# A change to a kernel

A Trainium2 kernel in raw Bass. Each change is traced through the code before it is run; then its result is given, and at the end why.

## The inputs

The reference program's inputs, by name, type and shape:

~~~text
x: float32 [4, 512, 512]
ctx_512: float32 [4, 512, 128]
mask_SxS2_bk1: bool [512, 512]
mask_BxS2_bf0: bool [4, 512]
L0_xattn_Wq: float32 [128, 128]
L0_xattn_bq: float32 [128]
L0_xattn_Wk: float32 [128, 128]
L0_xattn_bk: float32 [128]
L0_ffn_router_w: float32 [512, 8]
L0_ffn_gate_up_w: float32 [8, 512, 512]
L0_ffn_down_w: float32 [8, 256, 512]
L0_ffn_shared_gate_w: float32 [512, 256]
L0_ffn_shared_up_w: float32 [512, 256]
L0_ffn_shared_down_w: float32 [256, 512]
~~~

## The kernel

This version passes the check below. Parts that the changes do not touch are left out, as marked.

~~~python
import numpy as np
import concourse.bass as bass
from concourse import mybir
from contextlib import ExitStack
P = 128
B, S, D, H = 4, 512, 512, 128
T = B * S
TILES = T // P
RT = S // P
# ... lines 10 to 16 stand in the diff
SCALING = float(H) ** -0.5
BIG = 3e38
MASKED = -1e30
# ... lines 20 to 27 stand in the diff
    out_t = out.rearrange("(t p) d -> t p d", p=P)
    xn_dram = nc.dram_tensor("xn_rows", (T, D), f32, kind="Internal").ap()
    xn_t = xn_dram.rearrange("(t p) d -> t p d", p=P)
    stack = ExitStack()
    with stack:
        def sb(name, shape, dt=f32):
            return stack.enter_context(nc.sbuf_tensor(name, shape, dt))
        def sem(name):
# ... lines 36 to 67 stand in the diff
        mv2 = sb("mv2", [P, SLOTS, 2])
        ve1 = sb("ve1", [P, SLOTS])
        ve2 = sb("ve2", [P, SLOTS])
        rstd1 = sb("rstd1", [P, SLOTS])
        rstd2 = sb("rstd2", [P, SLOTS])
# ... lines 73 to 87 stand in the diff
        jscatter = sb("jscatter", [P, ROUTED], i32)
        gidx = sb("gidx", [P, SLOTS, 1], i32)
# ... lines 90 to 92 left out
        def old(name_, shape):
            n = int(np.prod(shape[1:]))
            at, spare[0] = spare[0], spare[0] + n
            letters = "abc"[:len(shape) - 1]
# ... lines 97 to 130 stand in the diff
        hole = sb("hole", [P, ROUTED])
        jf = sb("jf", [P, ROUTED])
        bank = [stack.enter_context(nc.psum_tensor(f"bank{i}", [P, 512], f32)) for i in range(8)]
        ps_score = bank[0:2]
        ps_xnT = bank[2:4]
        ps_logit = bank[4]
# ... lines 137 to 152 stand in the diff
        wT_ps, wT_ready, ctxT_ps, ctxT_ready, proj_ps, proj_ready = (
            sem("wT_ps"), sem("wT_ready"), sem("ctxT_ps"), sem("ctxT_ready"), sem("proj_ps"), sem("proj_ready"))
        bq_ready = sem("bq_ready")
        q_ready, score_ps, xstat, bn1_s, bn2_s, ve1_s, ve2_s = (
            sem("q_ready"), sem("score_ps"), sem("xstat"), sem("bn1_s"), sem("bn2_s"), sem("ve1_s"), sem("ve2_s"))
        rstd1_s, rstd2_s, pen_s, raw_s, max_s, nbias_s, exp_s, rinv_s, x2_s, mv2_s, xn_s = (
# ... lines 159 to 167 stand in the diff
        consts_s, prob_s, G_s, R_s, OB_s = sem("consts_s"), sem("prob_s"), sem("G_s"), sem("R_s"), sem("OB_s")
        rsum_s, rsraw_s = sem("rsum_s"), sem("rsraw_s")
        gidx_s, sidx_s = sem("gidx_s"), sem("sidx_s")
        pool_step, dve_step = sem("pool_step"), sem("dve_step")
        first_table = sem("first_table")
        block = stack.enter_context(nc.Block())
        def shift(q, r, by):
            return q + (r + by) // SLOTS, (r + by) % SLOTS
        def before(engine, value):
            if not isinstance(value, int):
                value = engine.snap(engine.to_reg(value))
                engine.wait_ge(c_pool, 1)
            return value
        def num(q, r):
            return SLOTS * q + r
# ... lines 183 to 201 stand in the diff
                sp.dma_start(out_t[t], x2[:, r, :]).then_inc(st_x2[r], 16)
                if not last:
# ... lines 204 to 214 stand in the diff
                    sp.wait_ge(st_x2[r], 16 * B)
                else:
                    sp.wait_ge(y_s, n - SLOTS + 1)
                    sp.wait_ge(jxT_ps, n - SLOTS + 1)
                sp.wait_ge(st_xn[r], 16 * B)
                sp.dma_start(xg[:, r, :], xn_t[n]).then_inc(ld_xg[r], 16)
                sp.dma_start(x2[:, r, :], out_t[n]).then_inc(ld_x2[r], 16)
            def shared_store(q, r):
                n = num(q, r)
                sp.wait_ge(y_s, n + 1)
# ... lines 225 to 236 stand in the diff
            def then(ins):
                steps[0] += 1
# ... lines 239 to 244 left out
            g.memset(ones[:], 1.0)
            g.memset(mhalf[:], -0.5).then_inc(c_pool, 1)
# ... lines 247 to 256 stand in the diff
            pool.wait_ge(pen_ready0, 2)
            def penalty(q, r):
                if not (isinstance(q, int) and q == 0):
                    pool.wait_ge(max_s, before(pool, num(q, r) - SLOTS + 1))
                g.tensor_tensor(pen[:, r, :], mask_pen[:, r, :], kpad_pen[:, q, :], ALU.add).then_inc(pen_s, 1)
            def inv_std(q, r, stat_s, mv, ve, ve_s, rstd, rstd_s):
                t = num(q, r)
                pool.wait_ge(stat_s, before(pool, t + 1))
# ... lines 265 to 270 stand in the diff
                    inv_std(nq, nr, xstat, mv1, ve1, ve1_s, rstd1, rstd1_s)
                    penalty(nq, nr)
# ... lines 273 to 280 stand in the diff
            with pool.Fori(1, B - 1) as b:
                for r in range(RT):
# ... lines 283 to 292 left out
            iota(idx8, [[0, TILES], [-1, E]], E, 0).then_inc(first_table, 1)
# ... lines 294 to 296 left out
            iota(iota1[:], [[1, P]], 1, 0)
            iota(pidx[:], [[0, 1]], T + 1, 1)
            then(g.memset(triangle[:], 1.0))
            g.affine_select(out=triangle[:], in_=triangle[:], compare_op=ALU.is_gt, fill=0.0, base=0,
                            pattern=[[1, P]], channel_multiplier=-1).then_inc(consts_s, 1)
            pool.wait_ge(G_s, 1)
            pool.wait_ge(prob_s, 1)
            then(g.tensor_tensor(R[:, :, 0], G[:, :, 0:ROUTED], G[:, :, 1:NG], ALU.subtract))
            then(g.tensor_tensor(R[:, :, 1], R[:, :, 0],
                                 prob[:].rearrange("p k t -> p (k t)").unsqueeze(2).to_broadcast([P, K * TILES, ROUTED]),
                                 ALU.mult))
            g.tensor_tensor(R[:, :, 0], R[:, :, 0],
                            tok1[:].rearrange("p k t -> p (k t)").unsqueeze(2).to_broadcast([P, K * TILES, ROUTED]),
                            ALU.mult).then_inc(R_s, 1)
            pool.wait_ge(table_s, 1)
            def gather(q, r):
                n = num(q, r)
                pool.wait_ge(jxT_ps, before(pool, n - SLOTS + 1))
                g.tensor_copy(gidx[:, r, :], jgather[:, bass.ds(n - TILES, 1)]).then_inc(gidx_s, 1)
                pool.wait_ge(gidx_s, before(pool, n - TILES + 1))
                g.indirect_dma_start(
                    out=xg[:, r, :], out_offset=None, in_=xn_dram,
                    in_offset=bass.IndirectOffsetOnAxis(ap=gidx[:, r, :], axis=0),
                    bounds_check=T - 1).then_inc(gt_xg[r], 16)
            def scatter(q, r, after_scatter=True):
                n = num(q, r)
                g.tensor_copy(sidx[:, r, :], jscatter[:, bass.ds(n - TILES, 1)]).then_inc(sidx_s, 1)
                pool.wait_ge(sidx_s, before(pool, n - TILES + 1))
                pool.wait_ge(y_s, before(pool, n + 1))
                if after_scatter:
                    pq, pr = shift(q, r, -1)
                    pool.wait_ge(add_y[pr], before(pool, 16 * (pq - J0 + 1)))
                g.indirect_dma_start(
                    out=out, out_offset=bass.IndirectOffsetOnAxis(ap=sidx[:, r, :], axis=0),
                    in_=y[:, r, :], in_offset=None, bounds_check=T + P - 1, compute_op=ALU.add).then_inc(add_y[r], 16)
            for r in range(SLOTS):
                gather(J0, r)
            for r in range(SLOTS):
                pool.wait_ge(st_y[r], 16 * J0)
# ... lines 336 to 350 left out
            for r in range(SLOTS):
                pool.wait_ge(add_y[r], 16 * (QL + (1 if r < ROUTED % SLOTS else 0)))
        @block.scalar
        def _(act):
            a = nc.scalar
            act.dma_start(mask_in[:], mask.rearrange("(r p) s -> p r s", p=P)).then_inc(ld_mask, 16)
            act.dma_start(kpad_in[:].rearrange("p b s -> p (b s)"),
                          kpad.rearrange("b s -> (b s)").partition_broadcast(P)).then_inc(ld_mask, 16)
            act.wait_ge(ld_small, 64)
            a.mul(bqk[:, 0:1], bqk[:, 0:1], SCALING).then_inc(bq_ready, 1)
            act.wait_ge(wT_ps, 1)
            a.copy(wqkT[:].rearrange("p w o -> p (w o)"), ps_proj[0][:, 0:2 * H]).then_inc(wT_ready, 1)
            act.wait_ge(bq_ready, 1)
            for b in range(B):
                act.wait_ge(ctxT_ps, b + 1)
                a.copy(ctxT[:, b % 2, :], ps_ctxT[:]).then_inc(ctxT_ready, 1)
# ... lines 367 to 370 left out
            def q_copy(q, r):
# ... lines 372 to 374 left out
                a.copy(q_tile[:, r, :], qT[:, bass.ds(P * t, P)]).then_inc(q_ready, 1)
            def expo(q, r):
                t = num(q, r)
                act.wait_ge(nbias_s, t + 1)
                a.activation(sc[:, r, :], sc[:, r, :], ACT.Exp, bias=nbias[:, r:r + 1], scale=rstd1[:, r:r + 1],
                             accum_out=rowsum[:, r:r + 1]).then_inc(exp_s, 1)
            def xnT_copy(q, r):
# ... lines 382 to 387 stand in the diff
                if not early(tq):
# ... lines 389 to 398 stand in the diff
                for d in range(RT):
                    step(*shift(b, LAG, d))
            for t in range(TILES - LAG, TILES):
                step(t // RT, t % RT, drop_q=True)
            xnT_copy(B - 1, RT - 2)
# ... lines 404 to 490 stand in the diff
                if not (isinstance(q, int) and q == 0):
                    dve.wait_ge(st_xn[r], 16 * q)
                    dve.wait_ge(xnT_ps, t - SLOTS + 1)
# ... lines 494 to 509 stand in the diff
                for d in range(RT):
# ... lines 511 to 518 stand in the diff
                steps[0] += 1
                ins.then_inc(dve_step, 1)
# ... lines 521 to 523 left out
            def choose():
                dve.wait_ge(first_table, 1)
                dve.wait_ge(lg_s, 1)
                src = lg[:]
                for k in range(K):
# ... lines 529 to 533 left out
                    if k == 0:
                        then(v.scalar_tensor_tensor(lg2, oh[:, 0], -BIG, lg[:], ALU.mult, ALU.add))
                        src = lg2
                v.tensor_scalar(top[:], top[:], -88.0, BIG, ALU.max, ALU.min).then_inc(top_s, 1)
                v.tensor_tensor(ohs[:], oh[:, 0], oh[:, 1], ALU.add).then_inc(oh_s, 1)
            def count():
# ... lines 540 to 543 left out
                v.reciprocal(prob[:], prob[:]).then_inc(prob_s, 1)
# ... lines 545 to 566 left out
            def job_of_choice():
                then(v.tensor_tensor(G, wide(slots, [P, K * TILES, NG]),
                                     a128[:].unsqueeze(1).to_broadcast([P, K * TILES, NG]), ALU.is_ge))
                v.tensor_reduce(acol[:], G[:, :, 1:NG], X, ALU.add).then_inc(G_s, 1)
                dve.wait_ge(G_s, 1)
                then(v.scalar_tensor_tensor(bcol[:], acol[:], -float(P), slots, ALU.mult, ALU.add))
            def row_of_choice(half):
                c0, c1 = half * TILES, (half + 1) * TILES
                v.tensor_tensor(OB[:, c0:c1], iota1[:].unsqueeze(1).to_broadcast([P, TILES, P]),
                                wide(bcol[:, c0:c1], [P, TILES, P]), ALU.is_equal).then_inc(OB_s, 1)
            def job_experts():
                then(v.tensor_scalar(ntile[:, 0], ntile[:, 3], float(P), 1.0, ALU.mult, ALU.add))
# ... lines 579 to 585 stand in the diff
                v.tensor_scalar(jgather[:], amap[:, 0], -1.0, 0.0, ALU.add, ALU.max)
# ... lines 587 to 605 stand in the diff
                if isinstance(q, int) and 0 < q <= J0:
                    dve.wait_ge(st_y[r], 16 * q)
                elif not isinstance(q, int) or q > J0:
                    dve.wait_ge(add_y[r], 16 * (q - J0))
                if shared:
                    dve.wait_ge(ld_x2[r], 16 * (q + 1))
# ... lines 612 to 624 stand in the diff
            count()
            job_step(0, 3, shared=True)
# ... lines 627 to 630 left out
            row_of_choice(0)
            job_step(1, 2, shared=True)
# ... lines 633 to 657 stand in the diff
            tn = nc.tensor
            pe.wait_ge(c_pool, 1)
            pe.wait_ge(ld_small, 64)
            for w in range(2):
                last = tn.transpose(ps_proj[0][:, w * H:(w + 1) * H], wqk[:, w, :], ident[:])
            last.then_inc(wT_ps, 1)
            pe.wait_ge(ld_ctx, 16)
            for b in range(B):
                if b:
                    pe.wait_ge(ctxT_ready, b)
                for r in range(RT):
                    last = tn.transpose(ps_ctxT[:, r * P:(r + 1) * P], ctx_in[:, b * RT + r, :], ident[:])
                last.then_inc(ctxT_ps, 1)
# ... lines 671 to 673 left out
                for w in range(2):
                    if b:
                        pe.wait_ge(proj_ready, 2 * b - 1 + w)
                    tn.matmul(ps_proj[w][:], wqkT[:, w, :], ctxT[:, b % 2, :], start=True, stop=True).then_inc(proj_ps, 1)
            pe.wait_ge(proj_ready, 2 * B)
            pe.wait_ge(ld_rw, 16)
            def scores(q, r):
                t = num(q, r)
                pe.wait_ge(q_ready, t + 1)
                if not (isinstance(q, int) and num(q, r) < 2):
                    pe.wait_ge(raw_s, t - 1)
                tn.matmul(ps_score[r % 2][:], q_tile[:, r, :], kT[:, bass.ds(S * q, S)], start=True,
                          stop=True).then_inc(score_ps, 1)
            def xn_transpose(q, r):
# ... lines 688 to 691 left out
                for k in range(KC):
                    last = tn.transpose(ps_xnT[r % 2][:, k * P:(k + 1) * P], xn[:, r, k * P:(k + 1) * P], ident[:])
                last.then_inc(xnT_ps, 1)
            def logits(q, r):
                t = num(q, r)
                pe.wait_ge(xnT_ready, t + 1)
                for k in range(KC):
                    last = tn.matmul(ps_logit[:, bass.ds(E * t, E)], xT[:, r % 2, k, :], rw[:, k, :],
                                     start=(k == 0), stop=(k == KC - 1))
                last.then_inc(logit_ps, 1)
            def step(q, r, last=False):
                if not last:
                    scores(*shift(q, r, 1))
                pq, pr = shift(q, r, -2)
# ... lines 706 to 719 left out
            def x_transpose(q, r):
                n = num(q, r)
                if isinstance(q, int) and q < J0:
# ... lines 723 to 760 stand in the diff
                if not early(pq):
                    h_transpose(pq, pr)
                gate_up(q, r)
                if not last:
                    x_transpose(*shift(q, r, 1))
                if not early(pq):
                    down(pq, pr)
# ... lines 768 to 774 stand in the diff
            pe.wait_ge(oh_s, 1)
            tn.matmul(ps_rank[:, 0:TILES * E], triangle[:], ohs[:].rearrange("p t e -> p (t e)"), start=True, stop=True)
# ... lines 777 to 782 left out
            for i in range(K * TILES):
                last = tn.matmul(ps_map[:, 0:2 * ROUTED], OB[:, i, :], R[:, i].rearrange("p a j -> p (a j)"),
                                 start=(i == 0), stop=(i == K * TILES - 1))
            last.then_inc(map_ps, 1)
# ... lines 787 to 794 stand in the diff
                    job_step(q, r)
            for r in range(JOBS % SLOTS):
# ... lines 797 to 800 left out
        'L0_xattn_bk', 'L0_ffn_router_w', 'L0_ffn_gate_up_w', 'L0_ffn_down_w', 'L0_ffn_shared_gate_w',
        'L0_ffn_shared_up_w', 'L0_ffn_shared_down_w']
# ... lines 803 to 809 stand in the diff
        arrays[f"in_{name}"] = a
        args.append(nc.dram_tensor(f"in_{name}", a.shape, mybir.dt.from_np(a.dtype), kind="ExternalInput").ap())
# ... lines 812 to 815 left out
~~~

## The check

Each version is built for the chip and then run in the instruction-level simulator with its race detector on. The run must end, and the outputs must be finite and agree with the reference within bounds. A version can fail by a data race, a semaphore race, a deadlock, NaN or inf, wrong values, a read of memory that it has not written, or a refusal by the build. The simulator fills memory that was never written with NaN and refuses most reads of bytes that still belong to an earlier tile.

## Change 1, to the kernel above

~~~diff
--- before.py
+++ after.py
@@ -10,7 +10,9 @@
 KC = D // P
 E, K, I = 8, 2, 256
 IC = I // P
-SHARED = E
+SHARED = 0
+LATE = E // 2 + 2
+CH = 2
 ROUTED = (K * T + E * (P - 1)) // P
 JOBS = TILES + ROUTED
 EPS = 1e-5
@@ -20,8 +22,10 @@
 LAG = 2
 HEAD = RT + LAG
 LOOP_END = B - 1
+SCRATCH = 2048
 SLOTS = 4
 def build(nc, x, ctx, mask, kpad, wq, bq, wk, bk, router_w, gate_up_w, down_w, sg_w, su_w, sd_w, out):
+    f32r = mybir.dt.float32r
     f32, bf16, i32, u8 = mybir.dt.float32, mybir.dt.bfloat16, mybir.dt.int32, mybir.dt.uint8
     ALU, ACT, X = mybir.AluOpType, mybir.ActivationFunctionType, mybir.AxisListType.X
     x_t = x.rearrange("b (r p) d -> (b r) p d", p=P)
@@ -36,32 +40,53 @@
             return stack.enter_context(nc.semaphore(name))
         def sems(name, n=SLOTS):
             return [sem(f"{name}{i}") for i in range(n)]
-        gu = sb("gu", [P, E + 1, KC, 2 * I])
-        dn = sb("dn", [P, E + 1, IC, D])
+        LN = E + 1 - LATE
+        under = ExitStack()
+        def u(name, shape, dt=f32):
+            return under.enter_context(nc.sbuf_tensor(name, shape, dt))
+        u("gu_hi_head", [P, LATE, KC, 2 * I])
+        qkT = u("qkT", [P, 2 * T])
+        ctx_in = u("ctx_in", [P, TILES, H])
+        u("dn_hi_head", [P, LATE, IC, D])
+        ctxT = u("ctxT", [P, 2, S])
+        mask_in = u("mask_in", [P, RT, S], u8)
+        kpad_in = u("kpad_in", [P, B, S], u8)
+        q_tile = u("q_tile", [P, SLOTS, P])
+        u("dn_hi_rest", [P, LN * IC * D - 2 * S - (RT + B) * S // 4 - SLOTS * P])
+        u("gu_lo_head", [P, LATE, KC, 2 * I], bf16)
+        pens = u("pens", [P, RT + B + SLOTS, S], bf16)
+        u("dn_lo_head", [P, LATE, IC, D], bf16)
+        wqk = u("wqk", [P, 2, H])
+        wqkT = u("wqkT", [P, 2, H])
+        oh = u("oh", [P, K, TILES, E])
+        ohs = u("ohs", [P, TILES, E])
+        triangle = u("triangle", [P, P])
+        iota1 = u("iota1", [P, P])
+        u("dn_lo_rest", [P, LN * IC * D - 8 * H - 2 * K * TILES * E - 2 * TILES * E - 4 * P], bf16)
+        xT = u("xT", [P, 2, KC, P])
+        xn = u("xn", [P, SLOTS, D])
+        under.close()
+        gu_hi = sb("gu_hi", [P, E + 1, KC, 2 * I], f32r)
+        dn_hi = sb("dn_hi", [P, E + 1, IC, D], f32r)
+        gu_lo = sb("gu_lo", [P, E + 1, KC, 2 * I], bf16)
+        dn_lo = sb("dn_lo", [P, E + 1, IC, D], bf16)
+        x_hi = sb("x_hi", [P, 2, KC, P], f32r)
+        x_lo = sb("x_lo", [P, 2, KC, P], f32r)
+        h_lo = sb("h_lo", [P, 2, IC, P], f32r)
+        x_bf = sb("x_bf", [P, 2, KC, P], bf16)
+        mask_pen = pens[:, 0:RT]
+        kpad_pen = pens[:, RT:RT + B]
+        pen = pens[:, RT + B:]
+        qT = qkT[:, 0:T]
+        kT = qkT[:, T:2 * T]
+        stage = sb("stage", [P, 3, CH, D])
         rw = sb("rw", [P, KC, E])
-        wqk = sb("wqk", [P, 2, H])
-        wqkT = sb("wqkT", [P, 2, H])
         bqk = sb("bqk", [P, 2])
         ident = sb("ident", [P, P])
         ones = sb("ones", [P, P])
-        triangle = sb("triangle", [P, P])
-        ctx_all = sb("ctx_all", [P, TILES * H + 2 * S])
-        ctx_in = ctx_all[:, 0:TILES * H].rearrange("p (t h) -> p t h", h=H)
-        ctxT = ctx_all[:, TILES * H:].rearrange("p (a s) -> p a s", a=2)
-        qkT = sb("qkT", [P, 2 * T])
-        qT = qkT[:, 0:T]
-        kT = qkT[:, T:2 * T]
-        q_tile = sb("q_tile", [P, SLOTS, P])
-        mask_in = sb("mask_in", [P, RT, S], u8)
-        kpad_in = sb("kpad_in", [P, B, S], u8)
-        pens = sb("pens", [P, RT + B + SLOTS, S], bf16)
-        mask_pen = pens[:, 0:RT]
-        kpad_pen = pens[:, RT:RT + B]
-        pen = pens[:, RT + B:]
         xin = sb("xin", [P, SLOTS, D])
         sc = sb("sc", [P, SLOTS, S])
         x2 = sb("x2", [P, SLOTS, D])
-        xn = sb("xn", [P, SLOTS, D])
         bn1 = sb("bn1", [P, SLOTS, 6])
         mv1 = sb("mv1", [P, SLOTS, 2])
         bn2 = sb("bn2", [P, SLOTS, 6])
@@ -73,15 +98,13 @@
         rowmax = sb("rowmax", [P, SLOTS])
         nbias = sb("nbias", [P, SLOTS])
         rowsum = sb("rowsum", [P, SLOTS])
-        rsraw = sb("rsraw", [P, SLOTS])
         rinv = sb("rinv", [P, SLOTS])
         mhalf = sb("mhalf", [P, 1])
         xg = sc
-        xT = sb("xT", [P, 2, KC, P])
-        sg = sb("sg", [P, 2, I])
+        y = xin
         h = sb("h", [P, 2, I])
-        hT = sb("hT", [P, 2, IC, P])
-        y = xin
+        h_hi = sb("h_hi", [P, 2, IC, P], f32r)
+        h_bf = sb("h_bf", [P, 2, IC, P], bf16)
         jprob = sb("jprob", [P, JOBS])
         jexpert = sb("jexpert", [P, JOBS], i32)
         jgather = sb("jgather", [P, ROUTED], i32)
@@ -97,34 +120,32 @@
             return pens[:].rearrange("p r s -> p (r s)").bitcast(f32)[:, at:at + n].rearrange(
                 f"p ({' '.join(letters)}) -> p {' '.join(letters)}", **dict(zip(letters[1:], shape[2:])))
         G = old("G", [P, K * TILES, NG])
-        lg = sb("lg", [P, TILES, E])
         eq = old("eq", [P, TILES, E])
         key = old("key", [P, TILES, E])
         lg2 = old("lg2", [P, TILES, E])
-        oh = sb("oh", [P, K, TILES, E])
-        ohs = sb("ohs", [P, TILES, E])
+        idx8 = old("idx8", [P, TILES, E])
+        rank = old("rank", [P, 2, TILES, E])
+        cum = old("cum", [P, 2, TILES, E])
+        k128 = old("k128", [P, E, TILES])
+        cmp = old("cmp", [P, E, TILES])
+        place = old("place", [P, TILES, E])
+        ecmp = old("ecmp", [P, ROUTED, E])
+        lg = sb("lg", [P, TILES, E])
         top = sb("top", [P, K, TILES])
         best = sb("best", [P, TILES])
         prob = sb("prob", [P, K, TILES])
         pexp = sb("pexp", [P, K, TILES])
-        idx8 = old("idx8", [P, TILES, E])
-        rank = old("rank", [P, 2, TILES, E])
-        cum = old("cum", [P, 2, TILES, E])
         cnt = sb("cnt", [P, E])
-        k128 = old("k128", [P, E, TILES])
-        cmp = old("cmp", [P, E, TILES])
         ntile = sb("ntile", [P, 4, E])
-        place = old("place", [P, TILES, E])
         slot1 = sb("slot1", [P, K, TILES])
         base = sb("base", [P, E])
         a128 = sb("a128", [P, NG])
-        R = ctx_all[:, 0:K * TILES * 2 * ROUTED].rearrange("p (c m a) -> p c m a", m=2, a=ROUTED)
         acol = sb("acol", [P, K * TILES])
         bcol = sb("bcol", [P, K * TILES])
         tok1 = sb("tok1", [P, K, TILES])
-        iota1 = sb("iota1", [P, P])
         OB = qkT[:].rearrange("p (c j) -> p c j", j=P)
-        ecmp = sb("ecmp", [P, ROUTED, E])
+        R = stage[:].rearrange("p s c d -> p (s c d)")[:, 0:K * TILES * 2 * ROUTED].rearrange(
+            "p (c m a) -> p c m a", m=2, a=ROUTED)
         efl = sb("efl", [P, ROUTED])
         amap = sb("amap", [P, 2, ROUTED])
         pidx = sb("pidx", [P, 1])
@@ -137,16 +158,18 @@
         ps_ctxT = bank[7]
         ps_proj = bank[5:7]
         ps_g = bank[0:2]
-        ps_xT = bank[2]
+        ps_xT = [bank[2], bank[7]]
         ps_hT = bank[3]
         ps_y = bank[5:7]
         ps_rank = bank[4]
-        ps_map = bank[7]
-        ld_ctx, ld_small, ld_mask, ld_rw, ld_ws, ld_w = sem("ld_ctx"), sem("ld_small"), sem("ld_mask"), sem("ld_rw"), sem("ld_ws"), sem("ld_w")
+        ps_map = bank[4]
+        ld_ctx, ld_small, ld_mask, ld_rw = sem("ld_ctx"), sem("ld_small"), sem("ld_mask"), sem("ld_rw")
         ld_x, st_x2, st_xn = sems("ld_x"), sems("st_x2"), sems("st_xn")
         ld_xg, ld_x2, st_y = sems("ld_xg"), sems("ld_x2"), sems("st_y")
         gt_xg, add_y = sems("gt_xg"), sems("add_y")
         st_trash = sem("st_trash")
+        ld_st = sems("ld_st", 3)
+        hi_s, lo_s = sem("hi_s"), sem("lo_s")
         c_pool = sem("c_pool")
         c_zero = sem("c_zero")
         pen_ready0 = sem("pen_ready0")
@@ -159,9 +182,9 @@
             sem("rstd1_s"), sem("rstd2_s"), sem("pen_s"), sem("raw_s"), sem("max_s"), sem("nbias_s"), sem("exp_s"),
             sem("rinv_s"), sem("x2_s"), sem("mv2_s"), sem("xn_s"))
         xnT_ps, xnT_ready, logit_ps = sem("xnT_ps"), sem("xnT_ready"), sem("logit_ps")
-        jxT_ps, jxT_s, g_ps, silu_s, h_s, hT_ps, hT_s, y_ps, y_s = (
-            sem("jxT_ps"), sem("jxT_s"), sem("g_ps"), sem("silu_s"), sem("h_s"), sem("hT_ps"), sem("hT_s"),
-            sem("y_ps"), sem("y_s"))
+        jxT_ps, xhi_s, xbf_s, xlo_s, g_ps, silu_s, h_s, hT_ps, hhi_s, hbf_s, hlo_s, y_ps, y_s = (
+            sem("jxT_ps"), sem("xhi_s"), sem("xbf_s"), sem("xlo_s"), sem("g_ps"), sem("silu_s"), sem("h_s"),
+            sem("hT_ps"), sem("hhi_s"), sem("hbf_s"), sem("hlo_s"), sem("y_ps"), sem("y_s"))
         lg_s, top_s, pexp_s, oh_s, rank_ps, rank_s, map_ps, map_s, table_s = (
             sem("lg_s"), sem("top_s"), sem("pexp_s"), sem("oh_s"), sem("rank_ps"), sem("rank_s"),
             sem("map_ps"), sem("map_s"), sem("table_s"))
@@ -183,19 +206,35 @@
         J0 = TILES // SLOTS
         def early(q):
             return isinstance(q, int) and q < 0
+        def third(pair, place, i):
+            return pair[0][:, place, CH * i:CH * (i + 1), :] if i < 2 else pair[1][:, place]
+        gu_src = gate_up_w.rearrange("e (k p) f -> e p k f", p=P)
+        dn_src = down_w.rearrange("e (k p) d -> e p k d", p=P)
+        def chunk_number(expert, i):
+            return 3 * (expert + 1) + i
         @block.sync
         def _(sp):
             sp.dma_start(wqk[:, 0, :], wq).then_inc(ld_small, 16)
             sp.dma_start(wqk[:, 1, :], wk).then_inc(ld_small, 16)
             sp.dma_start(bqk[:, 0:1], bq.rearrange("(p o) -> p o", o=1)).then_inc(ld_small, 16)
             sp.dma_start(bqk[:, 1:2], bk.rearrange("(p o) -> p o", o=1)).then_inc(ld_small, 16)
-            sp.dma_start(ctx_in, ctx.rearrange("b (r p) h -> p (b r) h", p=P)).then_inc(ld_ctx, 16)
+            sp.dma_start(ctx_in[:], ctx.rearrange("b (r p) h -> p (b r) h", p=P)).then_inc(ld_ctx, 16)
             for r in range(SLOTS):
                 sp.dma_start(xin[:, r, :], x_t[r]).then_inc(ld_x[r], 16)
             sp.dma_start(rw[:], router_w.rearrange("(k p) e -> p k e", p=P)).then_inc(ld_rw, 16)
-            sp.dma_start(gu[:, SHARED, :, 0:I], sg_w.rearrange("(k p) f -> p k f", p=P)).then_inc(ld_ws, 16)
-            sp.dma_start(gu[:, SHARED, :, I:2 * I], su_w.rearrange("(k p) f -> p k f", p=P)).then_inc(ld_ws, 16)
-            sp.dma_start(dn[:, SHARED], sd_w.rearrange("(k p) d -> p k d", p=P)).then_inc(ld_ws, 16)
+            for i in range(2):
+                for half, w in enumerate((sg_w, su_w)):
+                    sp.dma_start(stage[:, i, :, half * I:(half + 1) * I],
+                                 w.rearrange("(k p) f -> p k f", p=P)[:, CH * i:CH * (i + 1), :]).then_inc(ld_st[i], 16)
+            sp.dma_start(stage[:, 2, 0, :], sd_w.rearrange("(k p) d -> p k d", p=P)[:, 0, :]).then_inc(ld_st[2], 16)
+            sp.dma_start(stage[:, 2, 1, :], sd_w.rearrange("(k p) d -> p k d", p=P)[:, 1, :]).then_inc(ld_st[2], 16)
+            def weights(expert, i):
+                c = chunk_number(expert, i)
+                sp.wait_ge(hi_s, c - 2)
+                sp.wait_ge(lo_s, c - 2)
+                src = gu_src[expert, :, CH * i:CH * (i + 1), :] if i < 2 else dn_src[expert]
+                for a in range(CH):
+                    sp.dma_start(stage[:, i, a, :], src[:, a, :]).then_inc(ld_st[i], 16)
             def attention_io(q, r, last=False):
                 t = num(q, r)
                 sp.wait_ge(x2_s, t + 1)
@@ -204,11 +243,17 @@
                     sp.dma_start(xin[:, r, :], x_t[t + SLOTS]).then_inc(ld_x[r], 16)
                 sp.wait_ge(xn_s, t + 1)
                 sp.dma_start(xn_t[t], xn[:, r, :]).then_inc(st_xn[r], 16)
+            for i in range(3):
+                weights(0, i)
             with sp.Fori(0, B - 1) as b:
                 for r in range(RT):
                     attention_io(b, r)
+                    if r < 3:
+                        weights(b + 1, r)
             for r in range(RT):
                 attention_io(B - 1, r, last=True)
+                if r < 3:
+                    weights(B, r)
             def shared_load(q, r):
                 n = num(q, r)
                 if isinstance(q, int) and q == 0:
@@ -225,12 +270,16 @@
                 sp.dma_start(out_t[n], y[:, r, :]).then_inc(st_y[r], 16)
             for r in range(SLOTS):
                 shared_load(0, r)
-            with sp.Fori(0, TILES // SLOTS - 1) as q:
+            for q in range(J0 - 1):
                 for r in range(SLOTS):
                     shared_store(q, r)
                     shared_load(q + 1, r)
-            for r in range(SLOTS):
-                shared_store(TILES // SLOTS - 1, r)
+            sp.wait_ge(map_ps, 1)
+            for e in range(B + 1, E):
+                for i in range(3):
+                    weights(e, i)
+                shared_store(J0 - 1, e - B - 1)
+            shared_store(J0 - 1, SLOTS - 1)
         @block.gpsimd
         def _(pool):
             steps = [0]
@@ -247,10 +296,6 @@
             zeros = xT[:].rearrange("p s k t -> p (s k t)")[:, 0:D]
             then(g.memset(zeros, 0.0))
             g.dma_start(out_t[TILES], zeros).then_inc(st_trash, 16)
-            for e in range(E):
-                act_w = gate_up_w[e].rearrange("(k p) f -> p k f", p=P)
-                g.dma_start(gu[:, e], act_w).then_inc(ld_w, 16)
-                g.dma_start(dn[:, e], down_w[e].rearrange("(k p) d -> p k d", p=P)).then_inc(ld_w, 16)
             pool.wait_ge(ld_mask, 32)
             g.tensor_scalar(mask_pen, mask_in[:], MASKED, None, ALU.mult).then_inc(pen_ready0, 1)
             g.tensor_scalar(kpad_pen, kpad_in[:], MASKED, None, ALU.mult).then_inc(pen_ready0, 1)
@@ -265,6 +310,10 @@
                 g.tensor_scalar(ve[:, r:r + 1], mv[:, r, 1:2], EPS, None, ALU.add).then_inc(ve_s, 1)
                 pool.wait_ge(ve_s, before(pool, t + 1))
                 g.tensor_tensor(rstd[:, r:r + 1], ve[:, r:r + 1], mhalf[:], ALU.pow).then_inc(rstd_s, 1)
+            def low_part(place, i, c):
+                pool.wait_ge(hi_s, before(pool, c + 1))
+                g.tensor_tensor(third((gu_lo, dn_lo), place, i), stage[:, i],
+                                third((gu_hi, dn_hi), place, i).bitcast(f32), ALU.subtract).then_inc(lo_s, 1)
             def step(q, r, first=False, last=False):
                 if not last:
                     nq, nr = shift(q, r, 1)
@@ -273,8 +322,12 @@
                 if not first:
                     pq, pr = shift(q, r, -1)
                     inv_std(pq, pr, mv2_s, mv2, ve2, ve2_s, rstd2, rstd2_s)
+                if r < 3:
+                    low_part(q + 1, r, chunk_number(q, r))
             inv_std(0, 0, xstat, mv1, ve1, ve1_s, rstd1, rstd1_s)
             penalty(0, 0)
+            for i in range(3):
+                low_part(SHARED, i, i)
             step(0, 0, first=True)
             for r in range(1, RT):
                 step(0, r)
@@ -382,6 +435,9 @@
                 t = num(q, r)
                 act.wait_ge(xnT_ps, t + 1)
                 a.copy(xT[:, r % 2].rearrange("p k t -> p (k t)"), ps_xnT[r % 2][:]).then_inc(xnT_ready, 1)
+            def high_part(place, i, c, visit):
+                act.wait_ge(ld_st[i], 32 * (visit + 1))
+                a.copy(third((gu_hi, dn_hi), place, i), stage[:, i]).then_inc(hi_s, 1)
             def step(q, r, drop_q=False):
                 expo(q, r)
                 tq, tr = shift(q, r, -2)
@@ -389,10 +445,14 @@
                     xnT_copy(tq, tr)
                 if not drop_q:
                     q_copy(*shift(q, r, 2))
+                if r < 3:
+                    high_part(q + 1, r, chunk_number(q, r), q + 1)
             act.wait_ge(proj_ready, 2 * B)
             act.wait_ge(st_trash, 16)
             q_copy(0, 0)
             q_copy(0, 1)
+            for i in range(3):
+                high_part(SHARED, i, i, 0)
             for t in range(HEAD):
                 step(t // RT, t % RT)
             with act.Fori(1, LOOP_END) as b:
@@ -404,87 +464,108 @@
             xnT_copy(B - 1, RT - 1)
             act.wait_ge(logit_ps, TILES)
             a.copy(lg[:].rearrange("p t e -> p (t e)"), ps_logit[:, 0:TILES * E]).then_inc(lg_s, 1)
-            def jxT_copy(q, r):
+            def x_high(q, r):
                 n = num(q, r)
                 act.wait_ge(jxT_ps, n + 1)
-                a.copy(xT[:, r % 2].rearrange("p k t -> p (k t)"), ps_xT[:]).then_inc(jxT_s, 1)
+                if not (isinstance(q, int) and n < 2):
+                    act.wait_ge(g_ps, n - 1)
+                bank_ = ps_xT[r % 2][:].rearrange("p (k t) -> p k t", k=KC)
+                a.copy(x_hi[:, r % 2], bank_).then_inc(xhi_s, 1)
+                a.copy(x_bf[:, r % 2], bank_).then_inc(xbf_s, 1)
+            def h_high(q, r):
+                n = num(q, r)
+                act.wait_ge(hT_ps, n + 1)
+                if not (isinstance(q, int) and n < 2):
+                    act.wait_ge(y_ps, n - 1)
+                bank_ = ps_hT[:, 0:I].rearrange("p (c t) -> p c t", c=IC)
+                a.copy(h_hi[:, r % 2], bank_).then_inc(hhi_s, 1)
+                a.copy(h_bf[:, r % 2], bank_).then_inc(hbf_s, 1)
             def silu(q, r):
                 n = num(q, r)
                 act.wait_ge(g_ps, n + 1)
-                a.activation(sg[:, r % 2, :], ps_g[r % 2][:, 0:I], ACT.Silu,
+                if not (isinstance(q, int) and n < 2):
+                    act.wait_ge(hT_ps, n - 1)
+                a.activation(h[:, r % 2, :], ps_g[r % 2][:, 0:I], ACT.Silu,
                              scale=jprob[:, bass.ds(n, 1)]).then_inc(silu_s, 1)
             def job_step(q, r, last=False):
+                pq, pr = shift(q, r, -1)
+                if not early(pq):
+                    h_high(pq, pr)
                 silu(q, r)
                 if not last:
-                    jxT_copy(*shift(q, r, 1))
+                    x_high(*shift(q, r, 1))
             act.wait_ge(first_table, 1)
-            jxT_copy(0, 0)
+            for r in range(SLOTS):
+                act.wait_ge(st_xn[r], 16 * B)
+            act.wait_ge(logit_ps, TILES)
+            x_high(0, 0)
             act.wait_ge(top_s, 1)
             a.activation(pexp[:], top[:], ACT.Exp, scale=-1.0).then_inc(pexp_s, 1)
-            job_step(0, 0)
-            job_step(0, 1)
+            for n in range(2):
+                job_step(0, n)
             act.wait_ge(rank_ps, 1)
             a.copy(rank.rearrange("p a t e -> p (a t e)"), ps_rank[:, 0:2 * TILES * E]).then_inc(rank_s, 1)
-            job_step(0, 2)
-            job_step(0, 3)
-            for r in range(SLOTS):
-                job_step(1, r)
-            job_step(2, 0)
-            job_step(2, 1)
+            for n in range(2, 10):
+                job_step(n // SLOTS, n % SLOTS)
             act.wait_ge(map_ps, 1)
             a.copy(amap[:].rearrange("p a j -> p (a j)"), ps_map[:, 0:2 * ROUTED]).then_inc(map_s, 1)
-            job_step(2, 2)
-            job_step(2, 3)
-            for r in range(SLOTS):
-                job_step(3, r)
-            act.wait_ge(table_s, 1)
+            for n in range(10, TILES):
+                if n == TILES - 1:
+                    act.wait_ge(table_s, 1)
+                job_step(n // SLOTS, n % SLOTS)
+                for c in (2 * (n - 10), 2 * (n - 10) + 1):
+                    e, i = B + c // 3, c % 3
+                    high_part(e + 1, i, chunk_number(e, i), e + 1)
             QF = JOBS // SLOTS
-            with act.Fori(TILES // SLOTS, QF) as q:
+            with act.Fori(J0, QF) as q:
                 for r in range(SLOTS):
                     job_step(q, r)
             for r in range(JOBS % SLOTS):
                 job_step(QF, r, last=(r == JOBS % SLOTS - 1))
+            h_high(QF, JOBS % SLOTS - 1)
         @block.vector
         def _(dve):
             v = nc.vector
-            def stats(q, r, src, arrived, arrived_at, bn, bn_s, mv, mv_s):
-                t = num(q, r)
-                dve.wait_ge(arrived, arrived_at)
-                v.bn_stats(bn[:, r, :], src[:, r, :]).then_inc(bn_s, 1)
-                dve.wait_ge(bn_s, before(dve, t + 1))
+            def x_stats(q, r):
+                dve.wait_ge(ld_x[r], 16 * (q + 1))
+                v.bn_stats(bn1[:, r, :], xin[:, r, :]).then_inc(bn1_s, 1)
+            def x2_stats(q, r):
+                dve.wait_ge(x2_s, num(q, r) + 1)
+                v.bn_stats(bn2[:, r, :], x2[:, r, :]).then_inc(bn2_s, 1)
+            def aggregate(q, r, bn, bn_s, mv, mv_s):
+                dve.wait_ge(bn_s, before(dve, num(q, r) + 1))
                 v.bn_aggr(mv[:, r, :], bn[:, r, :]).then_inc(mv_s, 1)
-            def x_stats(q, r):
-                stats(q, r, xin, ld_x[r], 16 * (q + 1), bn1, bn1_s, mv1, xstat)
-            def scores(q, r):
+            def raw_scores(q, r):
                 t = num(q, r)
                 dve.wait_ge(score_ps, t + 1)
                 dve.wait_ge(xstat, t + 1)
                 v.scalar_tensor_tensor(sc[:, r, :], xin[:, r, :], mv1[:, r, 0:1], ps_score[r % 2][:],
                                        ALU.subtract, ALU.mult).then_inc(raw_s, 1)
+            def mask_and_max(q, r):
+                t = num(q, r)
                 dve.wait_ge(raw_s, before(dve, t + 1))
                 dve.wait_ge(pen_s, before(dve, t + 1))
                 v.tensor_tensor_reduce(out=sc[:, r, :], in0=sc[:, r, :], in1=pen[:, r, :], scale=1.0, scalar=-BIG,
                                        op0=ALU.add, op1=ALU.max, accum_out=rowmax[:, r:r + 1]).then_inc(max_s, 1)
+            def neg_max(q, r):
+                t = num(q, r)
                 dve.wait_ge(max_s, t + 1)
                 dve.wait_ge(rstd1_s, t + 1)
                 v.scalar_tensor_tensor(nbias[:, r:r + 1], rowmax[:, r:r + 1], -1.0, rstd1[:, r:r + 1],
                                        ALU.mult, ALU.mult).then_inc(nbias_s, 1)
-            def residual(q, r):
-                t = num(q, r)
-                dve.wait_ge(exp_s, t + 1)
+            def kept_sum(q, r):
+                dve.wait_ge(exp_s, num(q, r) + 1)
                 v.scalar_tensor_tensor(rowsum[:, r:r + 1], rowmax[:, r:r + 1], MASKED / 2, rowsum[:, r:r + 1],
                                        ALU.is_gt, ALU.mult).then_inc(rsum_s, 1)
-                dve.wait_ge(rsum_s, t + 1)
-                v.reciprocal(rsraw[:, r:r + 1], rowsum[:, r:r + 1]).then_inc(rsraw_s, 1)
-                dve.wait_ge(rsraw_s, t + 1)
-                v.scalar_tensor_tensor(rinv[:, r:r + 1], rowmax[:, r:r + 1], MASKED / 2, rsraw[:, r:r + 1],
-                                       ALU.is_gt, ALU.mult).then_inc(rinv_s, 1)
-                dve.wait_ge(rinv_s, t + 1)
+            def inv_sum(q, r):
+                dve.wait_ge(rsum_s, num(q, r) + 1)
+                v.reciprocal(rinv[:, r:r + 1], rowsum[:, r:r + 1]).then_inc(rinv_s, 1)
+            def residual(q, r):
+                dve.wait_ge(rinv_s, num(q, r) + 1)
                 if not (isinstance(q, int) and q == 0):
                     dve.wait_ge(st_x2[r], 16 * q)
                 v.scalar_tensor_tensor(x2[:, r, :], sc[:, r, :], rinv[:, r:r + 1], xin[:, r, :],
                                        ALU.mult, ALU.add).then_inc(x2_s, 1)
-                stats(q, r, x2, x2_s, t + 1, bn2, bn2_s, mv2, mv2_s)
             def normal(q, r):
                 t = num(q, r)
                 dve.wait_ge(rstd2_s, t + 1)
@@ -494,16 +575,29 @@
                 v.tensor_scalar(xn[:, r, :], x2[:, r, :], mv2[:, r, 0:1], rstd2[:, r:r + 1],
                                 ALU.subtract, ALU.mult).then_inc(xn_s, 1)
             def step(q, r, last=False):
+                one, two = shift(q, r, -1), shift(q, r, -2)
+                lag1, lag2 = not early(one[0]), not early(two[0])
+                raw_scores(q, r)
+                if lag1:
+                    kept_sum(*one)
+                mask_and_max(q, r)
+                if lag1:
+                    inv_sum(*one)
+                neg_max(q, r)
+                if lag1:
+                    residual(*one)
                 if not last:
                     x_stats(*shift(q, r, 1))
-                scores(q, r)
-                pq, pr = shift(q, r, -1)
-                if not early(pq):
-                    residual(pq, pr)
-                pq, pr = shift(q, r, -2)
-                if not early(pq):
-                    normal(pq, pr)
+                if lag1:
+                    x2_stats(*one)
+                if not last:
+                    aggregate(*shift(q, r, 1), bn1, bn1_s, mv1, xstat)
+                if lag2:
+                    normal(*two)
+                if lag1:
+                    aggregate(*one, bn2, bn2_s, mv2, mv2_s)
             x_stats(0, 0)
+            aggregate(0, 0, bn1, bn1_s, mv1, xstat)
             for t in range(HEAD):
                 step(t // RT, t % RT)
             with dve.Fori(1, LOOP_END) as b:
@@ -511,8 +605,12 @@
                     step(*shift(b, LAG, d))
             for t in range(TILES - LAG, TILES):
                 step(t // RT, t % RT, last=(t == TILES - 1))
+            kept_sum(B - 1, RT - 1)
+            inv_sum(B - 1, RT - 1)
             residual(B - 1, RT - 1)
             normal(B - 1, RT - 2)
+            x2_stats(B - 1, RT - 1)
+            aggregate(B - 1, RT - 1, bn2, bn2_s, mv2, mv2_s)
             normal(B - 1, RT - 1)
             steps = [0]
             def then(ins):
@@ -579,7 +677,7 @@
                 then(v.tensor_tensor(ecmp[:], wide(a128[:, 0:ROUTED], [P, ROUTED, E]),
                                      ntile[:, 0].unsqueeze(1).to_broadcast([P, ROUTED, E]), ALU.is_ge))
                 then(v.tensor_reduce(efl[:], ecmp[:], X, ALU.add))
-                v.tensor_scalar(jexpert[:, TILES:JOBS], efl[:], float(E - 1), None, ALU.min)
+                v.tensor_scalar(jexpert[:, TILES:JOBS], efl[:], float(E - 1), 1.0, ALU.min, ALU.add)
             def tables():
                 dve.wait_ge(map_s, 1)
                 then(v.tensor_scalar(hole[:], amap[:, 0], 0.0, None, ALU.is_equal))
@@ -587,19 +685,31 @@
                 then(v.scalar_tensor_tensor(jf[:], hole[:], pidx[:], amap[:, 0], ALU.mult, ALU.add))
                 v.tensor_copy(jprob[:, TILES:JOBS], amap[:, 1])
                 v.tensor_scalar(jscatter[:], jf[:], -1.0, None, ALU.add).then_inc(table_s, 1)
-            def hT_copy(q, r):
-                n = num(q, r)
-                dve.wait_ge(hT_ps, n + 1)
-                if n is not None and not (isinstance(q, int) and num(q, r) < 2):
+            def h_low(q, r):
+                n = num(q, r)
+                dve.wait_ge(hhi_s, n + 1)
+                if not (isinstance(q, int) and n < 2):
                     dve.wait_ge(y_ps, n - 1)
-                v.tensor_copy(hT[:, r % 2].rearrange("p c t -> p (c t)"), ps_hT[:, 0:I]).then_inc(hT_s, 1)
+                v.tensor_tensor(h_lo[:, r % 2], ps_hT[:, 0:I].rearrange("p (c t) -> p c t", c=IC),
+                                h_hi[:, r % 2].bitcast(f32), ALU.subtract).then_inc(hlo_s, 1)
+            def x_low(q, r):
+                n = num(q, r)
+                dve.wait_ge(xbf_s, n + 1)
+                if not (isinstance(q, int) and n < 2):
+                    dve.wait_ge(g_ps, n - 1)
+                v.tensor_tensor(x_lo[:, r % 2], ps_xT[r % 2][:].rearrange("p (k t) -> p k t", k=KC),
+                                x_hi[:, r % 2].bitcast(f32), ALU.subtract).then_inc(xlo_s, 1)
+            def low_part(expert, i):
+                dve.wait_ge(hi_s, chunk_number(expert, i) + 1)
+                v.tensor_tensor(third((gu_lo, dn_lo), expert + 1, i), stage[:, i],
+                                third((gu_hi, dn_hi), expert + 1, i).bitcast(f32), ALU.subtract).then_inc(lo_s, 1)
             def gated(q, r):
                 n = num(q, r)
+                if isinstance(q, int) and n == TILES:
+                    dve.wait_ge(table_s, 1)
                 dve.wait_ge(silu_s, n + 1)
-                if not (isinstance(q, int) and num(q, r) < 2):
-                    dve.wait_ge(hT_ps, n - 1)
                 v.scalar_tensor_tensor(h[:, r % 2, :], ps_g[r % 2][:, I:2 * I], jprob[:, bass.ds(n, 1)],
-                                       sg[:, r % 2, :], ALU.mult, ALU.mult).then_inc(h_s, 1)
+                                       h[:, r % 2, :], ALU.mult, ALU.mult).then_inc(h_s, 1)
             def y_out(q, r, shared):
                 n = num(q, r)
                 dve.wait_ge(y_ps, n + 1)
@@ -612,13 +722,18 @@
                     v.tensor_tensor(y[:, r, :], ps_y[r % 2][:], x2[:, r, :], ALU.add).then_inc(y_s, 1)
                 else:
                     v.tensor_copy(y[:, r, :], ps_y[r % 2][:]).then_inc(y_s, 1)
-            def job_step(q, r, shared=False):
+            def job_step(q, r, shared=False, last=False):
                 pq, pr = shift(q, r, -1)
                 if not early(pq):
-                    hT_copy(pq, pr)
+                    h_low(pq, pr)
                 gated(q, r)
+                if not last:
+                    x_low(*shift(q, r, 1))
                 if not early(pq):
                     y_out(pq, pr, shared)
+            for r in range(SLOTS):
+                dve.wait_ge(st_xn[r], 16 * B)
+            x_low(0, 0)
             choose()
             for r in range(3):
                 job_step(0, r, shared=True)
@@ -633,25 +748,24 @@
             row_of_choice(1)
             job_step(1, 3, shared=True)
             job_experts()
-            job_step(2, 0, shared=True)
-            job_step(2, 1, shared=True)
-            job_step(2, 2, shared=True)
+            for n in range(8, 11):
+                job_step(n // SLOTS, n % SLOTS, shared=True)
             tables()
-            job_step(2, 3, shared=True)
-            for r in range(SLOTS):
-                job_step(3, r, shared=True)
+            for n in range(11, TILES + 1):
+                c0 = 2 * (n - 11)
+                for c in (c0, c0 + 1):
+                    low_part(B + c // 3, c % 3)
+                job_step(n // SLOTS, n % SLOTS, shared=True)
             QF = JOBS // SLOTS
-            dve.wait_ge(table_s, 1)
-            job_step(TILES // SLOTS, 0, shared=True)
             for r in range(1, SLOTS):
-                job_step(TILES // SLOTS, r)
-            with dve.Fori(TILES // SLOTS + 1, QF) as q:
+                job_step(J0, r)
+            with dve.Fori(J0 + 1, QF) as q:
                 for r in range(SLOTS):
                     job_step(q, r)
             for r in range(JOBS % SLOTS):
-                job_step(QF, r)
+                job_step(QF, r, last=(r == JOBS % SLOTS - 1))
             lq, lr = QF, JOBS % SLOTS - 1
-            hT_copy(lq, lr)
+            h_low(lq, lr)
             y_out(lq, lr, False)
         @block.tensor
         def _(pe):
@@ -723,38 +837,53 @@
                     pe.wait_ge(ld_xg[r], 16 * (q + 1))
                 else:
                     pe.wait_ge(gt_xg[r], 16 * (q - J0 + 1))
-                if not (isinstance(q, int) and num(q, r) == 0):
-                    pe.wait_ge(jxT_s, n)
+                if not (isinstance(q, int) and num(q, r) < 2):
+                    pe.wait_ge(xlo_s, n - 1)
                 for k in range(KC):
-                    last = tn.transpose(ps_xT[:, k * P:(k + 1) * P], xg[:, r, k * P:(k + 1) * P], ident[:])
+                    last = tn.transpose(ps_xT[r % 2][:, k * P:(k + 1) * P], xg[:, r, k * P:(k + 1) * P], ident[:])
                 last.then_inc(jxT_ps, 1)
             def expert(n):
                 return pe.value_load(jexpert[0:1, bass.ds(n, 1)], min_val=0, max_val=E)
             def gate_up(q, r):
                 n = num(q, r)
                 e = expert(n)
-                pe.wait_ge(jxT_s, n + 1)
+                pe.wait_ge(xhi_s, n + 1)
                 if not (isinstance(q, int) and num(q, r) < 2):
                     pe.wait_ge(h_s, n - 1)
                 for k in range(KC):
-                    last = tn.matmul(ps_g[r % 2][:], xT[:, r % 2, k, :], gu[:, e, k, :], start=(k == 0), stop=(k == KC - 1))
+                    tn.matmul(ps_g[r % 2][:], x_hi[:, r % 2, k, :], gu_hi[:, e, k, :], start=(k == 0), stop=False)
+                pe.wait_ge(xbf_s, n + 1)
+                for k in range(KC):
+                    tn.matmul(ps_g[r % 2][:], x_bf[:, r % 2, k, :], gu_lo[:, e, k, :], start=False, stop=False)
+                pe.wait_ge(xlo_s, n + 1)
+                for k in range(KC):
+                    last = tn.matmul(ps_g[r % 2][:], x_lo[:, r % 2, k, :], gu_hi[:, e, k, :], start=False,
+                                     stop=(k == KC - 1))
                 last.then_inc(g_ps, 1)
             def h_transpose(q, r):
                 n = num(q, r)
                 pe.wait_ge(h_s, n + 1)
                 if not (isinstance(q, int) and num(q, r) == 0):
-                    pe.wait_ge(hT_s, n)
+                    pe.wait_ge(hlo_s, n)
+                    pe.wait_ge(hbf_s, n)
                 for c in range(IC):
                     last = tn.transpose(ps_hT[:, c * P:(c + 1) * P], h[:, r % 2, c * P:(c + 1) * P], ident[:])
                 last.then_inc(hT_ps, 1)
             def down(q, r):
                 n = num(q, r)
                 e = expert(n)
-                pe.wait_ge(hT_s, n + 1)
+                pe.wait_ge(hhi_s, n + 1)
                 if not (isinstance(q, int) and num(q, r) < 2):
                     pe.wait_ge(y_s, n - 1)
                 for c in range(IC):
-                    last = tn.matmul(ps_y[r % 2][:], hT[:, r % 2, c, :], dn[:, e, c, :], start=(c == 0), stop=(c == IC - 1))
+                    tn.matmul(ps_y[r % 2][:], h_hi[:, r % 2, c, :], dn_hi[:, e, c, :], start=(c == 0), stop=False)
+                pe.wait_ge(hbf_s, n + 1)
+                for c in range(IC):
+                    tn.matmul(ps_y[r % 2][:], h_bf[:, r % 2, c, :], dn_lo[:, e, c, :], start=False, stop=False)
+                pe.wait_ge(hlo_s, n + 1)
+                for c in range(IC):
+                    last = tn.matmul(ps_y[r % 2][:], h_lo[:, r % 2, c, :], dn_hi[:, e, c, :], start=False,
+                                     stop=(c == IC - 1))
                 last.then_inc(y_ps, 1)
             def job_step(q, r, last=False):
                 pq, pr = shift(q, r, -1)
@@ -768,7 +897,7 @@
             pe.wait_ge(first_table, 1)
             pe.wait_ge(raw_s, TILES)
             x_transpose(0, 0)
-            pe.wait_ge(ld_ws, 16 * 3)
+            pe.wait_ge(lo_s, 3)
             job_step(0, 0)
             job_step(0, 1)
             pe.wait_ge(consts_s, 1)
@@ -787,8 +916,8 @@
             for n in range(10, TILES):
                 if n == TILES - 1:
                     pe.wait_ge(table_s, 1)
-                    pe.wait_ge(ld_w, 16 * 2 * E)
                 job_step(n // SLOTS, n % SLOTS)
+            pe.wait_ge(lo_s, 3 * (E + 1))
             QF = JOBS // SLOTS
             with pe.Fori(TILES // SLOTS, QF) as q:
                 for r in range(SLOTS):
@@ -803,7 +932,7 @@
 def kernel(**inputs):
     import concourse.bacc as _bacc
     from concourse.bass_utils import run_bass_kernel_spmd as _run
-    nc = _bacc.Bacc("TRN2", target_bir_lowering=False, num_devices=1)
+    nc = _bacc.Bacc("TRN2", target_bir_lowering=False, num_devices=1, dynamic_dma_scratch_size=SCRATCH)
     arrays, args = {}, []
     for name in _INS:
         a = np.ascontiguousarray(inputs[name])
~~~

### Trace

**Step 1. Hunks in order.**
- Constants: SHARED becomes 0, with LATE=6, CH=2 and SCRATCH=2048.
- Allocation: `under` tensors overlay gu_hi, dn_hi, gu_lo, dn_lo, x_hi, x_lo, h_lo and x_bf. New `stage` is [P,3,2,512].
- rsraw, sg and hT go. h_hi and h_bf are added.
- `R` becomes a view of `stage`; `OB` stays in qkT. ps_xT takes banks 2 and 7, and ps_map takes bank 4.
- Semaphores: ld_st[3], hi_s, lo_s and the xhi/xbf/xlo and hhi/hbf/hlo families replace ld_ws, ld_w, jxT_s and hT_s.
- Sync: `weights(expert, i)` streams chunks through stage.
- Pool: bulk weight loads go; `low_part` is added.
- Scalar: `high_part`, `x_high`, `h_high`; silu writes h.
- Vector: reordered attention step; `h_low`, `x_low`, `low_part`; jexpert gains +1.
- Tensor: three matmul passes each for gate_up and down.
- Build: smaller DMA scratch.

**Step 2. Do the overlays line up?** gu_hi is 9·4·512·4 = 73728 bytes. Its head is 49152, then qkT 16384 and ctx_in 8192 end at 73728.
dn_hi is 36864: head 24576, ctxT 4096, masks 4096, q_tile 2048 and rest 512·4 = 2048.
gu_lo is 36864: head 24576 plus pens 12288. dn_lo is 18432: head 12288, 4608 of named tensors and 768·2 = 1536.
xT (4096) lies under x_hi, and xn (8192) under x_lo, h_lo and x_bf. Places 0–5 are therefore free of older data, while 6–8 are not.

**Step 3. Space.** The overlay is 165888+12288 = 178176. Adding stage 12288, rw 128, bqk 8, ident and ones 1024, xin/sc/x2 24576 and h/h_hi/h_bf 5120 gives 221320.
The printed small arrays come to about 4000, so the total is near 225300. The limit is about 229376−2048 = 227328. Lines 90–92 are left out, so the last 2 KB cannot be fully accounted for; the printed part fits.

**Step 4. Stage schedule during attention.** `chunk_number` = 3(expert+1)+i. Shared chunks are 0–2, and expert 0 is 3–5.
`weights` waits hi_s and lo_s ≥ c−2, so chunk c−3, the previous user of stage i, is converted. First trip: weights(0,0), c=3, waits 1, supplied by high_part(0,0,0,0) and Pool's low_part.
ld_st[i] receives two increments of 16 per visit, and the reader waits 32(visit+1). Two DMAs share the semaphore, but the full 32 is awaited and the next visit is gated, so no early pass exists.
In the loop b=0..2, weights(b+1,r) loads experts 1, 2 and 3. After it, `weights(B, r)` loads expert 4, chunks 15–17, waiting for 13, 14 and 15.
The consumers at step (q,r) convert chunk 3(q+1)+r, which is expert q. Through q=3 they convert only expert 3, chunks 12–14. Expert 4 thus stays in stage unconverted when attention ends.

**Step 5. When is expert 4 read?** ScalarE, after `act.wait_ge(map_ps, 1)`, runs n=10: c=0, `e, i = B + c // 3, c % 3` = (4,0), visit 5, wait ld_st[0] ≥ 192.
Increments on ld_st[0] are shared 32 and experts 0–4 160, total 192. So that read expects the data loaded at the end of attention. Sync loads only `range(B + 1, E)`, experts 5–7, after map_ps; expert 4 is not loaded again.

**Step 6. Does R overwrite it?** R is `stage[...][:, 0:K * TILES * 2 * ROUTED]`. ROUTED = 5112//128 = 39, so it covers 32·78 = 2496 floats of stage's 3072: all of thirds 0 and 1, and 448 floats of third 2.
Pool writes it with `g.tensor_tensor(R[:, :, 0], G..., ALU.subtract)` after G_s and prob_s, then `R_s`. TensorE reads R in the map matmuls, which give map_ps. Those writes lie between the load in step 4 and the read in step 5.

**Step 7. Is there an order between the DMA into stage and Pool's write?** The Pool waits shown are G_s and prob_s, raised by VectorE. Their chain goes through top_s, pexp_s, lg_s and rank_s.
ld_st is awaited only in `high_part`, and the first ScalarE wait covering expert 4's load follows map_ps. The unprinted lines predate ld_st, so none names it.
Could sync supply the order? It issues weights(4,·) before shared_load, and the Trainium skill's DMA page states that completion is not FIFO per issuing engine, so this is left open here. TensorE's `pe.wait_ge(lo_s, 3)` concerns shared chunks only.
So the DMA write of chunks 15 and 16, and part of 17, and Pool's write of R touch the same bytes with no `ld_st` wait between them. The map matmul's read of R likewise follows no `ld_st` wait for that DMA.

**Step 8. And if the load happens to land early?** Then chunks 15 and 16 hold R when high_part reads them, giving place 5 (expert 4) routing numbers for gate/up weights. The outputs of expert 4's jobs would be finite and wrong. The placement fails either way.

**Step 9. Remaining overlays.** x_high writes x_hi over xT after `logit_ps, TILES` and st_xn. x_low waits xbf_s, hence the same, before writing over xn. Places 6–8 over OB and pens are written after map_ps, and VectorE's own uses of pens precede in its stream, with a `dve_step` wait behind the last of them. Closed.

**Step 10. Late schedule, deadlock?** weights(5,0) needs chunk 15 converted (VectorE n=11). VectorE n=12 needs chunk 18, loaded after that.
weights(7,0) follows shared_store(3,1), which needs y of job 13, written at VectorE n=14; chunk 24 is first wanted at n=14 by ScalarE and n=15 by VectorE. ScalarE's c=8,9 come after its job_step(14), which does not need those weights. No cycle.

**Step 11. Operands.** x_hi with gu_hi is f32r on both sides, and x_bf with gu_lo is bf16 on both. VectorE's h_low and x_low each take one PSUM input. Pool's low_part is SBUF only. ps_xT alternates banks 2 and 7, freed by xlo_s ≥ n−1, which follows both ScalarE reads through xbf_s. ps_hT is freed by hlo_s and hbf_s.
reciprocal of rowsum drops a later multiply by the mask test; kept_sum has already applied that test.

**Step 12. Weighing.** The stage/R overlap is structural on every schedule: no `ld_st` wait for expert 4 stands before Pool's R writes. A race detector should meet it before the output comparison, where wrong values from expert 4 would otherwise show. The tight space is a lesser risk. The forecast is a data race on `stage`.

Verdict before the run: it fails with a data race (chance of passing: 5 in 100).

### Result

The version failed with a data race.

~~~text
PsumBankConflict: PSUM bank conflict (core 0): DVE READ(bank3) and the earlier Activation READ(bank3) both use PSUM bank 3, partitions 0-31, and nothing orders them: the earlier instruction is Activation instruction #88 and engine DVE is only synchronized with Activation instructions through #87.
Prior Instruction I-1289 : ACT TensorCopy out=[dt.bfloat16@h_bf_set:[[512, 128], [1, 256]]] in=[dt.float32@bank3_set:[[512, 128], [1, 256]]]  update:S[hbf_s]++1
Current Instruction I-2058 : DVE TensorTensor wait:S[hhi_s]>=1 out=[dt.float32r@h_lo_set:[[512, 128], [1, 256]]] in=[dt.float32@bank3_set:[[512, 128], [1, 256]], dt.float32@h_hi_set:[[512, 128], [1, 256]]] op=AluOpType.subtract  update:S[hlo_s]++1
~~~

## Trying a fix

The message pairs two reads of bank 3: ScalarE's h_bf copy in `h_high` (Activation #88) and VectorE's subtract in `h_low`. VectorE waits `hhi_s` >= 1, raised by the preceding h_hi copy, #87, so #88 may still be reading. The change's `dve.wait_ge(hhi_s, n + 1)` set it off. Waiting `hbf_s` covers both copies, as `xbf_s` does in `x_low`.
Two faults lie behind it. Step 7's expert 4 load shares `stage` with R, so it must follow `map_ps`. Sync's store of job 11 needs `y_s` 12 from VectorE step 12, but VectorE first needs chunk 18, which sync loads only after that store: a cycle that step 10 missed. Interleaving late loads with stores cures both; moving R alone would leave the cycle.

~~~diff
--- before.py
+++ after.py
@@ -253,6 +253,4 @@
             for r in range(RT):
                 attention_io(B - 1, r, last=True)
-                if r < 3:
-                    weights(B, r)
             def shared_load(q, r):
                 n = num(q, r)
@@ -271,14 +269,20 @@
             for r in range(SLOTS):
                 shared_load(0, r)
-            for q in range(J0 - 1):
+            for q in range(J0 - 2):
                 for r in range(SLOTS):
                     shared_store(q, r)
                     shared_load(q + 1, r)
             sp.wait_ge(map_ps, 1)
-            for e in range(B + 1, E):
-                for i in range(3):
-                    weights(e, i)
-                shared_store(J0 - 1, e - B - 1)
-            shared_store(J0 - 1, SLOTS - 1)
+            late = [(e, i) for e in range(B, E) for i in range(3)]
+            for e, i in late[:3]:
+                weights(e, i)
+            for n in range(TILES - 2 * SLOTS, TILES):
+                q, r = n // SLOTS, n % SLOTS
+                shared_store(q, r)
+                if q < J0 - 1:
+                    shared_load(q + 1, r)
+                if n > TILES - 2 * SLOTS:
+                    for e, i in late[2 * n - 15:2 * n - 13]:
+                        weights(e, i)
         @block.gpsimd
         def _(pool):
@@ -688,5 +692,5 @@
             def h_low(q, r):
                 n = num(q, r)
-                dve.wait_ge(hhi_s, n + 1)
+                dve.wait_ge(hbf_s, n + 1)
                 if not (isinstance(q, int) and n < 2):
                     dve.wait_ge(y_ps, n - 1)
~~~

`hbf_s` orders the subtract after both bank 3 reads. Chunks 15 to 17 now load after R's last read. Chunks 18 and 19 follow the store of job 9, then two more follow each store, and 26 follows job 13's. Each is issued before VectorE's step that wants it, and `ld_st` still totals 192 at expert 4's reads. The risk is a further fault in parts that have not run yet, or in left-out lines; a pass is likelier than not. Chance of passing: 72 in 100.

The patched version passed the check.

The pass shows that the three edits together satisfy the check; neither the two faults behind the reported one nor their cures were run alone, and nothing was run on a chip. The patch cures the race and gives up expert 4's load during attention. "so it must follow `map_ps`" is too strong: converting chunks 15 to 17 before Pool writes `R`, with a wait for that, or moving `R`, also removes the overlap.

## Why change 1 failed

The rule is on the PSUM page of the Trainium skill: ScalarE and VectorE may not read one bank and quadrant at the same time. Before the change only VectorE's `hT_copy` read `ps_hT`, after `hT_ps`. On a chip, reads that overlap raise PSUM_COLLISION, and colliding readers mostly get wrong data; whether this kernel's reads would overlap there was not run.

The trace in hindsight. The forecast of a data race was right, but the race that was reported is another one. Step 12 decided it, choosing "a data race on `stage`". Step 11 looked at `ps_hT` but tested only its reuse by TensorE ("freed by hlo_s and hbf_s"), not VectorE's read against ScalarE's second copy.

Step 10's "No cycle" is false. It weighed `weights(7,0)` with the store before it, but `weights(5,0)` only against chunk 15 and not against `shared_store(2, 3)`, behind which it stands. That store waits for the output of job 11, which VectorE writes in step n=12, after `low_part(5, 0)` has asked for the chunk not yet loaded. The failing run stopped too early to show this deadlock.

The overlap of `stage` and `R` in steps 4 to 7 follows from the printed code, though step 7 leaned on left-out lines for Pool's waits. No run reported it, and the patched version removes it by loading expert 4 after `map_ps`. Step 3 left its total open; the patched version, with the same allocations, was built and passed.

To carry over. When a change makes two different engines access one PSUM bank and quadrant, check that waits order each access of the one against each access of the other, in either order. Accesses that overlap collide, reads against reads included, and a wait for the first of two copies does not cover the second.
